# A change to a kernel

A Trainium2 kernel in Tile for eight cores. Each change is traced through the code before it is run; then its result is given, and at the end why.

## The inputs

From the reference program:

~~~python
kernel_name = 'mk_flamingo_gated_d1_seqx_r8_827809'
~~~

The reference program's inputs, by name, type and shape, before any split over the cores:

~~~text
x: bfloat16 [16, 256, 128]
ctx_1024: bfloat16 [16, 1601, 128]
g_xattn: bfloat16 [1]
g_ffn: bfloat16 [1]
L0_xattn_ln_g: bfloat16 [128]
L0_xattn_ln_b: bfloat16 [128]
L0_xattn_cln_g: bfloat16 [128]
L0_xattn_cln_b: bfloat16 [128]
L0_xattn_Wq: bfloat16 [128, 1024]
L0_xattn_Wkv: bfloat16 [128, 128]
L0_xattn_Wo: bfloat16 [1024, 128]
L0_xattn_Wff1: bfloat16 [128, 1024]
L0_xattn_Wff2: bfloat16 [512, 128]
L0_ffn_router_w: bfloat16 [8, 128]
L0_ffn_w1: bfloat16 [8, 128, 512]
L0_ffn_w2: bfloat16 [8, 512, 128]
~~~

## The kernel

This version passes the check below.

~~~python
from collections import deque
import concourse.bass as bass
import concourse.tile as tile
from concourse import mybir
from concourse.masks import make_identity
BF = mybir.dt.bfloat16
F32 = mybir.dt.float32
I32 = mybir.dt.int32
U32 = mybir.dt.uint32
AF = mybir.ActivationFunctionType
OP = mybir.AluOpType
AX = mybir.AxisListType
ET = mybir.EngineType
EPS = 1e-5
def input_shard_spec():
    c = ("core_a", "core_b", "hbm")
    return {"x": (c, None, None), "ctx_1024": (c, None, None)}
def kernel(tc, ins, outs):
    nc = tc.nc
    out = outs[0]
    V, A, G, PE = nc.vector, nc.scalar, nc.gpsimd, nc.tensor
    x, ctx = ins["x"], ins["ctx_1024"]
    with (
        tc.sbuf_pool(name="const", bufs=1) as cp,
        tc.sbuf_pool(name="work", bufs=2) as wp,
        tc.sbuf_pool(name="ptile", bufs=4) as ptp,
        tc.psum_pool(name="ps_s", bufs=2) as ps_s,
        tc.psum_pool(name="ps_o", bufs=2) as ps_o,
        tc.psum_pool(name="ps_m", bufs=2) as ps_m,
        tc.manual_schedule(engines={ET.PE, ET.Activation, ET.DVE, ET.Pool}),
    ):
        xs = cp.tile([128, 2, 2, 128], BF, name="xs")
        cx = cp.tile([128, 2, 12, 128], BF, name="cx")
        cxt = cp.tile([128, 128], BF, name="cxt")
        cxl = cp.tile([2, 128], BF, name="cxl")
        wq = cp.tile([128, 1024], BF, name="wq")
        wkk = cp.tile([128, 128], BF, name="wkk")
        wk2 = cp.tile([128, 128], BF, name="wk2")
        wo = cp.tile([128, 8, 128], BF, name="wo")
        wf1 = cp.tile([128, 1024], BF, name="wf1")
        wf2 = cp.tile([128, 4, 128], BF, name="wf2")
        rw = cp.tile([8, 128], BF, name="rw")
        w1 = cp.tile([128, 8, 512], BF, name="w1")
        w2 = cp.tile([128, 8, 4, 128], BF, name="w2")
        cvec = cp.tile([128, 4], BF, name="cvec")
        ident = cp.tile([128, 128], BF, name="ident")
        gg = cp.tile([128, 2], BF, name="gg")
        def cmain(b):
            return ctx[b, 0:1536, :].rearrange("(p t) d -> p t d", t=12)
        make_identity(nc, ident[:])
        nc.sync.dma_start(out=xs[:, 0], in_=x[0].rearrange("(j p) d -> p j d", j=2))
        nc.sync.dma_start(out=cx[:, 0, 0:4], in_=cmain(0)[:, 0:4])
        for i, n in enumerate(("ln_g", "ln_b", "cln_g", "cln_b")):
            nc.scalar.dma_start(out=cvec[:, i : i + 1], in_=ins["L0_xattn_" + n][:].rearrange("(p o) -> p o", o=1))
        nc.sync.dma_start(out=wkk[:, 0:128], in_=ins["L0_xattn_Wkv"][:, :])
        nc.sync.dma_start(out=wq[:], in_=ins["L0_xattn_Wq"][:, :])
        nc.sync.dma_start(out=cx[:, 0, 4:12], in_=cmain(0)[:, 4:12])
        for b in range(2):
            nc.sync.dma_start(out=cxt[b * 64 : (b + 1) * 64, :], in_=ctx[b, 1536:1600, :])
        nc.sync.dma_start(out=cxl[:], in_=ctx[:, 1600, :])
        nc.sync.dma_start(out=xs[:, 1], in_=x[1].rearrange("(j p) d -> p j d", j=2))
        nc.sync.dma_start(out=cx[:, 1], in_=cmain(1))
        G.dma_start(out=gg[:, 0:1], in_=ins["g_xattn"][:].partition_broadcast(128))
        G.dma_start(out=gg[:, 1:2], in_=ins["g_ffn"][:].partition_broadcast(128))
        nc.sync.dma_start(out=rw[:], in_=ins["L0_ffn_router_w"][:, :])
        nc.sync.dma_start(out=wf1[:], in_=ins["L0_xattn_Wff1"][:, :])
        nc.sync.dma_start(out=wo[:], in_=ins["L0_xattn_Wo"][:, :].rearrange("(c p) d -> p c d", p=128))
        nc.sync.dma_start(out=wf2[:], in_=ins["L0_xattn_Wff2"][:, :].rearrange("(c p) d -> p c d", p=128))
        nc.sync.dma_start(out=w1[:], in_=ins["L0_ffn_w1"][:, :, :].rearrange("e d h -> d e h"))
        for e in range(8):
            nc.sync.dma_start(out=w2[:, e], in_=ins["L0_ffn_w2"][e].rearrange("(c p) d -> p c d", p=128))
        cv32 = cp.tile([128, 4], F32, name="cv32")
        tg = cp.tile([128, 2], F32, name="tg")
        qT = cp.tile([128, 2, 2, 8, 128], BF, name="qT")
        kT = [cp.tile([128, 1536], BF, name=f"kT{b}") for b in range(2)]
        ktt = [cp.tile([128, 64], BF, name=f"ktt{b}") for b in range(2)]
        ktl = [cp.tile([128, 2], BF, name=f"ktl{b}") for b in range(2)]
        va = [cp.tile([128, 12, 65], BF, name=f"va{b}") for b in range(2)]
        vt = [cp.tile([128, 65], BF, name=f"vt{b}") for b in range(2)]
        vl = [cp.tile([128, 65], F32, name=f"vl{b}") for b in range(2)]
        iota = cp.tile([128, 8], F32, name="iota")
        half_neg = cp.tile([128, 1], F32, name="half_neg")
        G.memset(half_neg[:], -0.5)
        for b in range(2):
            G.memset(va[b][:, :, 64:65], 1.0)
            G.memset(vt[b][:, 64:65], 1.0)
            G.memset(vl[b][:, 64:65], 1.0)
            G.memset(ktl[b][:], 0.0)
        for e in range(8):
            G.memset(iota[:, e : e + 1], float(e))
        def ln_stats(srcs, np_=128, eps=EPS, between=None):
            T = len(srcs)
            st = wp.tile([128, T, 6], F32, name="ln_st", tag=f"ln_st{T}")
            mv = wp.tile([128, T, 2], F32, name="ln_mv", tag=f"ln_mv{T}", bufs=4)
            rs = wp.tile([128, T], F32, name="ln_rs", tag=f"ln_rs{T}", bufs=4)
            for t, src in enumerate(srcs):
                V.bn_stats(st[:np_, t], src)
            if between:
                between()
            for t in range(T):
                V.bn_aggr(mv[:np_, t], st[:np_, t])
            vv = wp.tile([128, T], F32, name="ln_vv", tag=f"ln_vv{T}")
            V.tensor_scalar_add(vv[:np_], mv[:np_, :, 1], eps)
            G.tensor_tensor(out=rs[:np_], in0=vv[:np_], in1=half_neg[:np_].to_broadcast([np_, T]), op=OP.pow)
            return mv, rs
        def ln_out(eng, z, src, st, t, np_=128):
            mv, rs = st
            if eng is V:
                V.tensor_scalar(out=z, in0=src, scalar1=mv[:np_, t, 0:1], scalar2=rs[:np_, t : t + 1], op0=OP.subtract, op1=OP.mult)
            else:
                nm = wp.tile([128, 1], F32, name="ln_nm", bufs=4)
                G.tensor_scalar(out=nm[:np_], in0=mv[:np_, t, 0:1], scalar1=rs[:np_, t : t + 1], scalar2=-1.0, op0=OP.mult, op1=OP.mult)
                G.tensor_scalar(out=z, in0=src, scalar1=rs[:np_, t : t + 1], scalar2=nm[:np_], op0=OP.mult, op1=OP.add)
        def affine(eng, dst, src, k):
            if eng is A:
                A.activation(out=dst, in_=src, func=AF.Identity, scale=cv32[:, k : k + 1], bias=cv32[:, k + 1 : k + 2])
            else:
                V.tensor_scalar(out=dst, in0=src, scalar1=cv32[:, k : k + 1], scalar2=cv32[:, k + 1 : k + 2], op0=OP.mult, op1=OP.add)
        def copy(eng, dst, src):
            if eng is A:
                A.activation(out=dst, in_=src, func=AF.Copy)
            else:
                V.tensor_copy(dst, src)
        stats = {}
        xnT = cp.tile([128, 2, 2, 128], BF, name="xnT")
        zx = [cp.tile([128, 2, 128], BF, name=f"zx{b}") for b in range(2)]
        zc = [cp.tile([128, 12, 128], BF, name=f"zc{b}") for b in range(2)]
        cnT = [cp.tile([128, 1536], BF, name=f"cnT{b}") for b in range(2)]
        def x_tr(b, j, eng=V):
            pt = ps_m.tile([128, 128], BF, name="pt", tag="m")
            PE.transpose(pt[:], zx[b][:, j], ident[:])
            affine(eng, xnT[:, b, j], pt[:], 0)
        def scaled(eng, dst, src):
            if eng is A:
                A.activation(out=dst, in_=src, func=AF.Copy, scale=0.125)
            else:
                V.tensor_scalar(out=dst, in0=src, scalar1=0.125, scalar2=None, op0=OP.mult)
        def q_proj(b, j, c, engs=(V,)):
            n = 4 // len(engs)
            for k, eng in enumerate(engs):
                pq = ps_m.tile([128, n, 128], F32, name="pq", tag="m")
                for i in range(n):
                    cc = 4 * c + k * n + i
                    PE.matmul(pq[:, i], lhsT=wq[:, cc * 128 : (cc + 1) * 128], rhs=xnT[:, b, j], start=True, stop=True)
                scaled(eng, qT[:, b, j, 4 * c + k * n : 4 * c + (k + 1) * n], pq[:])
        def kv_tr(b, t0, T, eng=V):
            pt = ps_m.tile([128, 4, 128], BF, name="pt4", tag="m")
            for t in range(T):
                PE.transpose(pt[:, t], zc[b][:, t0 + t], ident[:])
            affine(eng, cnT[b][:, t0 * 128 : (t0 + T) * 128], pt[:, 0:T].rearrange("p j t -> p (j t)"), 2)
        def k_mm(b, t0, T, eng=V):
            pk = ps_m.tile([128, 512], F32, name="pk", tag="m")
            PE.matmul(pk[:, 0 : T * 128], lhsT=wk2[:], rhs=cnT[b][:, t0 * 128 : (t0 + T) * 128], start=True, stop=True)
            copy(eng, kT[b][:, t0 * 128 : (t0 + T) * 128], pk[:, 0 : T * 128])
        def v_mm(b, t0, T, eng=V):
            pv = ps_m.tile([128, 4, 64], F32, name="pv", tag="m")
            for t in range(T):
                PE.matmul(pv[:, t], lhsT=cnT[b][:, (t0 + t) * 128 : (t0 + t + 1) * 128], rhs=wkk[:, 64:128], start=True, stop=True)
            copy(eng, va[b][:, t0 : t0 + T, 0:64], pv[:, 0:T])
        zt = cp.tile([128, 128], BF, name="zt")
        zl = cp.tile([2, 128], BF, name="zl")
        cnt = cp.tile([128, 2, 128], BF, name="cnt")
        cnl = cp.tile([128, 2, 128], BF, name="cnl")
        def tail_ln():
            stats["t"] = ln_stats([cxt[:]])
            stats["l"] = ln_stats([cxl[:]], 2)
        def tail_out():
            ln_out(V, zt[:], cxt[:], stats["t"], 0)
            ln_out(V, zl[:], cxl[:], stats["l"], 0, 2)
        def tail_tr():
            pt = ps_m.tile([128, 130], BF, name="ptt", tag="m")
            PE.transpose(pt[:, 0:128], zt[:], ident[:])
            PE.transpose(pt[:, 128:130], zl[:], ident[0:2, 0:2])
            for b in range(2):
                affine(V, cnt[:, b, 0:64], pt[:, b * 64 : (b + 1) * 64], 2)
                affine(V, cnl[:, b, 0:1], pt[:, 128 + b : 129 + b], 2)
                G.tensor_copy(cnt[:, b, 64:128], cnt[:, b, 0:64])
                G.tensor_copy(cnl[:, b, 1:128], cnl[:, b, 0:1].to_broadcast([128, 127]))
        def tail_mm(b):
            pk = ps_m.tile([128, 256], F32, name="pkt", tag="m")
            PE.matmul(pk[:, 0:64], lhsT=wk2[:], rhs=cnt[:, b, 0:64], start=True, stop=True)
            PE.matmul(pk[:, 64:65], lhsT=wk2[:], rhs=cnl[:, b, 0:1], start=True, stop=True)
            PE.matmul(pk[:, 128:192], lhsT=cnt[:, b, :], rhs=wkk[:, 64:128], start=True, stop=True)
            PE.matmul(pk[:, 192:256], lhsT=cnl[:, b, :], rhs=wkk[:, 64:128], start=True, stop=True)
            V.tensor_copy(ktt[b][:], pk[:, 0:64])
            V.tensor_copy(ktl[b][0:64, 0:1], pk[0:64, 64:65])
            V.tensor_copy(ktl[b][64:128, 1:2], pk[64:128, 64:65])
            V.tensor_copy(vt[b][:, 0:64], pk[:, 128:192])
            V.tensor_copy(vl[b][:, 0:64], pk[:, 192:256])
        oi = [cp.tile([128, 16, 65], F32, name=f"oi{i}") for i in range(2)]
        base = [cp.tile([128, 16, 65], F32, name=f"base{i}") for i in range(2)]
        on = [cp.tile([128, 16, 64], BF, name=f"on{q}") for q in range(4)]
        plast = [cp.tile([128, 16], F32, name=f"pl{q}") for q in range(4)]
        rec = cp.tile([128, 4, 16, 1], F32, name="rec")
        def qcols(q, c, half):
            return qT[64 * half : 64 * half + 64, q // 2, q % 2, 4 * c : 4 * c + 4, :].rearrange("p h t -> p (h t)")
        def heads(t, c, half):
            return t[:, 8 * c + half : 8 * c + half + 7 : 2]
        def p_last(q):
            ps = ps_m.tile([128, 16], F32, name="psl", tag="m")
            for h in range(8):
                PE.matmul(ps[:, 2 * h : 2 * h + 2], lhsT=qT[:, q // 2, q % 2, h, :], rhs=ktl[q // 2][:], start=True, stop=True)
            A.activation(out=plast[q][:], in_=ps[:], func=AF.Exp)
            bc = plast[q][:].rearrange("p (h o) -> p h o", o=1).to_broadcast([128, 16, 65])
            G.tensor_mul(base[q % 2][:], bc, vl[q // 2][:].rearrange("p (o d) -> p o d", o=1).to_broadcast([128, 16, 65]))
        def finish_heads(q, c, os_, extra=None):
            tmp = [wp.tile([128, 4, 65], F32, name="otmp", bufs=4) for _ in range(2)]
            for half in range(2):
                V.tensor_add(tmp[half][:], heads(oi[q % 2], c, half), os_[half][:])
            for half in range(2):
                r = heads(rec[:, q], c, half)
                V.reciprocal(r, tmp[half][:, :, 64:65])
                eng = V if q == 3 and c == 1 and half == 0 else G
                eng.tensor_mul(heads(on[q], c, half), tmp[half][:, :, 0:64], r.to_broadcast([128, 4, 64]))
        class Tail:
            def __init__(self, q):
                self.q = q
            def qk(self, s):
                kt = ktt[self.q // 2]
                for c in range(2):
                    for half in range(2):
                        PE.matmul(s[64 * c : 64 * c + 64, half * 512 : (half + 1) * 512], lhsT=kt[64 * half : 64 * half + 64, :], rhs=qcols(self.q, c, half), start=True, stop=True)
            def pv(self, p):
                self.part(p, 0)
                return lambda: self.part(p, 1)
            def part(self, p, c):
                q = self.q
                os_ = [ps_m.tile([128, 4, 65], F32, name="om", tag="m") for _ in range(2)]
                r = slice(64 * c, 64 * c + 64)
                for half in range(2):
                    for i in range(4):
                        k = half * 4 + i
                        PE.matmul(os_[half][:, i], lhsT=p[r, k * 128 : (k + 1) * 128], rhs=vt[q // 2][r, :], start=i == 0, stop=True, skip_group_check=True)
                if q == 0 and c == 0:
                    finish_heads(q, c, os_)
                else:
                    for half in range(2):
                        V.tensor_add(heads(oi[q % 2], c, half), heads(base[q % 2], c, half), os_[half][:])
        class Main:
            def __init__(self, q, c, t, os_):
                self.q, self.c, self.t, self.os = q, c, t, os_
            def qk(self, s):
                b = self.q // 2
                for half in range(2):
                    PE.matmul(s[:, half * 512 : (half + 1) * 512], lhsT=kT[b][64 * half : 64 * half + 64, self.t * 128 : (self.t + 1) * 128], rhs=qcols(self.q, self.c, half), start=True, stop=True)
            def pv(self, p):
                q, c, t = self.q, self.c, self.t
                if t == 0:
                    self.os.extend(ps_o.tile([128, 4, 65], F32, name="o", tag="o") for _ in range(2))
                for half in range(2):
                    o = self.os[half]
                    for i in range(4):
                        k = half * 4 + i
                        PE.matmul(o[:, i], lhsT=p[:, k * 128 : (k + 1) * 128], rhs=va[q // 2][:, t], start=t == 0 and i == 0, stop=t == 11, skip_group_check=True)
                if t == 11:
                    if q == 0 and c == 0:
                        for half in range(2):
                            V.tensor_copy(heads(oi[0], c, half), self.os[half][:])
                    else:
                        finish_heads(q, c, self.os)
        def quarter(q):
            steps = []
            for c in range(2):
                os_ = []
                steps += [Main(q, c, t, os_) for t in range(12)]
            steps.insert(20 if q == 0 else 6, Tail(q))
            return steps
        table = {}
        def at(i, fn):
            table.setdefault(i, []).append(fn)
        def run_attention(steps):
            ps = []
            n = len(steps)
            rest = None
            for i in range(n + 2):
                if i < n:
                    s = ps_s.tile([128, 1024], F32, name="s", tag="s")
                    steps[i].qk(s)
                    p = ptp.tile([128, 1024], BF, name="p", tag="p")
                    A.activation(out=p[:], in_=s[:], func=AF.Exp)
                    ps.append(p)
                if rest:
                    rest()
                rest = steps[i - 2].pv(ps[i - 2]) if i >= 2 else None
                for fn in table.pop(i, ()):
                    fn()
            assert not table
        aT = cp.tile([128, 4, 512], BF, name="aT")
        fft = [cp.tile([128, 512], F32, name=f"fft{c}") for c in range(2)]
        def ff_gate(c):
            pg = ps_m.tile([128, 512], F32, name="pg", tag="m")
            PE.matmul(pg[:], lhsT=wf1[:, 512 + c * 128 : 512 + (c + 1) * 128], rhs=xnT[:].rearrange("p b j t -> p (b j t)"), start=True, stop=True)
            t = fft[c % 2]
            A.activation(out=t[:], in_=pg[:], func=AF.Tanh, scale=0.5)
            V.scalar_tensor_tensor(out=t[:], in0=t[:], scalar=1.0, in1=pg[:], op0=OP.add, op1=OP.mult)
        def ff_h(c):
            ph = ps_m.tile([128, 512], F32, name="ph", tag="m")
            PE.matmul(ph[:], lhsT=wf1[:, c * 128 : (c + 1) * 128], rhs=xnT[:].rearrange("p b j t -> p (b j t)"), start=True, stop=True)
            V.scalar_tensor_tensor(out=aT[:, c], in0=fft[c % 2][:], scalar=0.5, in1=ph[:], op0=OP.mult, op1=OP.mult)
        x2 = cp.tile([128, 4, 128], F32, name="x2")
        zT = cp.tile([128, 4, 128], BF, name="zT")
        cw = cp.tile([128, 4, 8], F32, name="cw")
        wr = cp.tile([128, 8], BF, name="wr")
        oT = [cp.tile([128, 8, 128], BF, name=f"oT{q}") for q in range(2)]
        z2 = [cp.tile([128, 128], BF, name=f"z2{q}") for q in range(2)]
        def consts2():
            prw = ps_m.tile([128, 8], BF, name="prw", tag="m")
            PE.transpose(prw[:], rw[:], ident[0:8, 0:8])
            V.tensor_copy(wr[:], prw[:])
            A.activation(out=tg[:], in_=gg[:], func=AF.Tanh)
        def o_tr(q, g):
            pt = ps_m.tile([128, 4, 128], BF, name="pto", tag="m")
            for i in range(4):
                c = g * 4 + i
                PE.transpose(pt[:, i], on[q][:, 2 * c : 2 * c + 2, :].rearrange("p h d -> p (h d)"), ident[:])
            V.tensor_copy(oT[q % 2][:, g * 4 : (g + 1) * 4], pt[:])
        def o_proj(q):
            po = ps_m.tile([128, 128], F32, name="po", tag="m")
            for c in range(4):
                PE.matmul(po[:], lhsT=aT[:, c, q * 128 : (q + 1) * 128], rhs=wf2[:, c], start=c == 0, stop=False)
            for c in range(8):
                PE.matmul(po[:], lhsT=oT[q % 2][:, c], rhs=wo[:, c], start=False, stop=c == 7)
            V.scalar_tensor_tensor(out=x2[:, q], in0=po[:], scalar=tg[:, 0:1], in1=xs[:, q // 2, q % 2], op0=OP.mult, op1=OP.add)
        def x2_ln(q):
            stats[q] = ln_stats([x2[:, q]])
        def x2_out(q):
            ln_out(V, z2[q % 2][:], x2[:, q], stats[q], 0)
        def z_tr(q):
            pt = ps_m.tile([128, 128], BF, name="ptz", tag="m")
            PE.transpose(pt[:], z2[q % 2][:], ident[:])
            V.tensor_copy(zT[:, q], pt[:])
        rt = {}
        def router_a(q):
            pr = ps_m.tile([128, 8], F32, name="pr", tag="m")
            lg = wp.tile([128, 8], F32, name="lg")
            mx = wp.tile([128, 8], F32, name="mx")
            ix = wp.tile([128, 8], U32, name="ix")
            fx = wp.tile([128, 8], F32, name="fx")
            e = wp.tile([128, 8], F32, name="re")
            t = wp.tile([128, 8], F32, name="rt")
            k = wp.tile([128, 8], F32, name="rk")
            sm = wp.tile([128, 4], F32, name="rsm")
            rt[q] = (lg, fx, e, t, k, sm)
            PE.matmul(pr[:], lhsT=zT[:, q], rhs=wr[:], start=True, stop=True)
            V.tensor_copy(lg[:], pr[:])
            V.max(mx[:], lg[:])
            V.max_index(ix[:], mx[:], lg[:])
            V.tensor_copy(fx[:], ix[:])
            V.tensor_scalar(out=lg[:], in0=lg[:], scalar1=mx[:, 0:1], scalar2=None, op0=OP.subtract)
        def router_b(q):
            lg, fx, e, t, k, sm = rt[q]
            A.activation(out=t[:], in_=lg[:], func=AF.Tanh, scale=0.5)
            V.tensor_scalar(out=e[:], in0=t[:], scalar1=-1.0, scalar2=1.0, op0=OP.mult, op1=OP.add)
            V.reciprocal(e[:], e[:])
            V.scalar_tensor_tensor(out=e[:], in0=t[:], scalar=1.0, in1=e[:], op0=OP.add, op1=OP.mult)
            V.tensor_scalar(out=k[:], in0=iota[:], scalar1=fx[:, 0:1], scalar2=None, op0=OP.is_equal)
            V.scalar_tensor_tensor(out=k[:], in0=iota[:], scalar=fx[:, 1:2], in1=k[:], op0=OP.is_equal, op1=OP.add)
            V.tensor_mul(t[:], k[:], e[:])
            V.tensor_reduce(out=sm[:, 0:1], in_=e[:], axis=AX.X, op=OP.add)
            V.tensor_reduce(out=sm[:, 1:2], in_=t[:], axis=AX.X, op=OP.add)
            V.scalar_tensor_tensor(out=sm[:, 2:3], in0=sm[:, 0:1], scalar=1e-9, in1=sm[:, 1:2], op0=OP.mult, op1=OP.add)
            V.reciprocal(sm[:, 3:4], sm[:, 2:3])
            V.tensor_scalar(out=cw[:, q], in0=t[:], scalar1=sm[:, 3:4], scalar2=tg[:, 1:2], op0=OP.mult, op1=OP.mult)
        def post(q, i):
            at(i, lambda: o_tr(q, 0))
            at(i + 1, lambda: o_tr(q, 1))
            at(i + 2, lambda: o_proj(q))
            at(i + 3, lambda: x2_ln(q))
            at(i + 4, lambda: x2_out(q))
            at(i + 6, lambda: z_tr(q))
            at(i + 7, lambda: router_a(q))
            at(i + 9, lambda: router_b(q))
        mine = [cp.tile([128, 128], BF, name=f"mine{q}") for q in range(4)]
        def moe(qs, between=()):
            n = len(qs)
            rhs = zT[:, qs[0] : qs[0] + n].rearrange("p q t -> p (q t)")
            per = 1 if n > 2 else 4 // n
            between = deque(between)
            pend = []
            def second(e, g):
                y = ps_o.tile([128, n, 128], F32, name="my", tag="o")
                for i in range(n):
                    for c in range(4):
                        PE.matmul(y[:, i], lhsT=g[:, c, i * 128 : (i + 1) * 128], rhs=w2[:, e, c], start=c == 0, stop=c == 3)
                for i in range(n):
                    dst = mine[qs[i]][:] if e == 7 else x2[:, qs[i]]
                    V.scalar_tensor_tensor(out=dst, in0=y[:, i], scalar=cw[:, qs[i], e : e + 1], in1=x2[:, qs[i]], op0=OP.mult, op1=OP.add)
            for e in range(8):
                g = wp.tile([128, 4, n * 128], BF, name="gl", tag=f"gl{n}", bufs=3)
                for hh in range(4 // (2 * per)) if per < 4 else range(1):
                    s = ps_s.tile([128, 2, 512], F32, name="mh", tag="s")
                    for bank in range(2 if per < 4 else 1):
                        for i in range(per):
                            c = (hh * 2 + bank) * per + i
                            PE.matmul(s[:, bank, i * n * 128 : (i + 1) * n * 128], lhsT=w1[:, e, c * 128 : (c + 1) * 128], rhs=rhs, start=True, stop=True)
                    if per == 4:
                        A.activation(out=g[:].rearrange("p c t -> p (c t)"), in_=s[:, 0], func=AF.Gelu)
                    else:
                        A.activation(out=g[:, hh * 2 * per : (hh + 1) * 2 * per].rearrange("p (k c) t -> p k (c t)", k=2), in_=s[:, :, 0 : per * n * 128], func=AF.Gelu)
                pend.append((e, g))
                if len(pend) > 1:
                    second(*pend.pop(0))
                if between:
                    between.popleft()()
            second(*pend.pop(0))
            while between:
                between.popleft()()
        def gather(q):
            every = cp.tile([128, 8, 128], BF, name=f"every{q}")
            with tc.collective(replica_groups=[list(range(8))], shared_outs=[every[:]], sems=1) as cc:
                (recv,) = cc.sems
                cc.remote_dma_broadcast_einops(every[:], mine[q][:], remote_sem=recv, repeat="R p f -> S p R f")
                cc.wait_inc(recv, 16, acquire=[every[:]])
            b, j = q // 2, q % 2
            dst = out[:, :, :].rearrange("(r b) (j p) d -> b j p r d", b=2, j=2)
            nc.sync.dma_start(out=dst[b, j], in_=every[:])
        EPS2 = EPS * EPS / (1.0 + EPS)
        def ctx_stats(b, t0, T):
            stats[b, t0] = ln_stats([cx[:, b, t0 + t] for t in range(T)])
        def ctx_out(b, t0, engs):
            for t, eng in enumerate(engs):
                ln_out(eng, zc[b][:, t0 + t], cx[:, b, t0 + t], stats[b, t0], t)
        warm = cp.tile([128, 512], BF, name="warm")
        V.memset(warm[:], 0.0)
        for _ in range(8):
            pw = ps_s.tile([128, 512], F32, name="pw", tag="s")
            PE.matmul(pw[:], lhsT=warm[:, 0:128], rhs=warm[:], start=True, stop=True)
        def gain_x():
            V.tensor_scalar(out=cv32[:, 0:1], in0=cvec[:, 0:1], scalar1=(1.0 + EPS) ** -0.5, scalar2=None, op0=OP.mult)
            V.tensor_copy(cv32[:, 1:2], cvec[:, 1:2])
        stx = ln_stats([xs[:, 0, 0], xs[:, 0, 1]], eps=EPS2)
        ctx_stats(0, 0, 2)
        gain_x()
        ln_out(V, zx[0][:, 0], xs[:, 0, 0], stx, 0)
        stats[0, 2] = ln_stats([cx[:, 0, 2], cx[:, 0, 3]], between=lambda: ctx_out(0, 0, (V, V)))
        V.tensor_copy(cv32[:, 2:4], cvec[:, 2:4])
        A.activation(out=wk2[:, 0:64], in_=wkk[:, 0:64], func=AF.Copy)
        A.activation(out=wk2[:, 64:128], in_=wkk[:, 0:64], func=AF.Copy)
        x_tr(0, 0, A)
        q_proj(0, 0, 0, (A, V))
        kv_tr(0, 0, 2, V)
        k_mm(0, 0, 2, A)
        ctx_out(0, 2, (V, V))
        kv_tr(0, 2, 2, A)
        v_mm(0, 0, 2, V)
        ctx_stats(0, 4, 4)
        ln_out(G, zx[0][:, 1], xs[:, 0, 1], stx, 1)
        def kv_group(b, t0, i, j, k):
            at(i, lambda: kv_tr(b, t0, 4))
            at(j, lambda: k_mm(b, t0, 4))
            at(k, lambda: v_mm(b, t0, 4))
        at(0, lambda: k_mm(0, 2, 2))
        at(0, lambda: ctx_out(0, 4, (V, V, G, G)))
        at(1, lambda: v_mm(0, 2, 2))
        kv_group(0, 4, 2, 3, 4)
        at(1, lambda: ctx_stats(0, 8, 4))
        at(3, lambda: ctx_out(0, 8, (V, G, G, G)))
        kv_group(0, 8, 6, 7, 8)
        at(9, lambda: q_proj(0, 0, 1))
        at(10, tail_ln)
        at(12, tail_out)
        at(14, tail_tr)
        at(15, lambda: tail_mm(0))
        at(16, lambda: x_tr(0, 1))
        at(17, lambda: p_last(0))
        at(18, lambda: [G.tensor_add(heads(oi[0], 0, half), heads(oi[0], 0, half), heads(base[0], 0, half)) for half in range(2)])
        at(18, lambda: q_proj(0, 1, 0))
        at(20, lambda: q_proj(0, 1, 1))
        at(24, lambda: p_last(1))
        at(25, consts2)
        def x1_stats():
            stats["x"] = ln_stats([xs[:, 1, 0], xs[:, 1, 1]], eps=EPS2)
        def x1_out():
            for j in range(2):
                ln_out(V, zx[1][:, j], xs[:, 1, j], stats["x"], j)
        at(16, x1_stats)
        at(19, x1_out)
        at(28, lambda: [x_tr(1, j) for j in range(2)])
        for g, (a, b, c, d, e) in enumerate(((27, 29, 31, 32, 35), (30, 36, 38, 40, 41), (37, 40, 43, 44, 45))):
            at(a, lambda g=g: ctx_stats(1, 4 * g, 4))
            at(b, lambda g=g: ctx_out(1, 4 * g, (V, V, G, G)))
            kv_group(1, 4 * g, c, d, e)
        at(42, lambda: tail_mm(1))
        for c in range(2):
            at(46 + c, lambda c=c: q_proj(1, 0, c))
            at(70 + 2 * c, lambda c=c: q_proj(1, 1, c))
        at(48, lambda: p_last(2))
        at(74, lambda: p_last(3))
        for c, i in enumerate((52, 54, 56, 60)):
            at(i, lambda c=c: ff_gate(c))
            at(i + 1, lambda c=c: ff_h(c))
        post(0, 62)
        post(1, 66)
        post(2, 78)
        run_attention(quarter(0) + quarter(1) + quarter(2) + quarter(3))
        moe([0, 1, 2], between=[lambda: (o_tr(3, 0), o_tr(3, 1)), lambda: (o_proj(3), x2_ln(3)), lambda: x2_out(3), lambda: z_tr(3), lambda: router_a(3), lambda: router_b(3)])
        for q in range(3):
            gather(q)
        moe([3])
        gather(3)
~~~

## The check

Each version is built for the chip and then run in the instruction-level simulator with its race detector on. The run must end, and the outputs must be finite and agree with the reference within bounds. A version can fail by a data race, a semaphore race, a deadlock, NaN or inf, wrong values, a read of memory that it has not written, or a refusal by the build. The simulator fills memory that was never written with NaN and refuses most reads of bytes that still belong to an earlier tile. Tile gives a tile its slot at its first write; tiles of one tag take their slots in the order in which the code first writes them, while other ready work may be reordered; a deadlock over slots is found when the kernel is built.

## Change 1, to the kernel above

~~~diff
--- before.py
+++ after.py
@@ -103,14 +103,16 @@
             V.tensor_scalar_add(vv[:np_], mv[:np_, :, 1], eps)
             G.tensor_tensor(out=rs[:np_], in0=vv[:np_], in1=half_neg[:np_].to_broadcast([np_, T]), op=OP.pow)
             return mv, rs
-        def ln_out(eng, z, src, st, t, np_=128):
+        def ln_out(z, src, st, t, np_=128):
             mv, rs = st
-            if eng is V:
-                V.tensor_scalar(out=z, in0=src, scalar1=mv[:np_, t, 0:1], scalar2=rs[:np_, t : t + 1], op0=OP.subtract, op1=OP.mult)
-            else:
-                nm = wp.tile([128, 1], F32, name="ln_nm", bufs=4)
-                G.tensor_scalar(out=nm[:np_], in0=mv[:np_, t, 0:1], scalar1=rs[:np_, t : t + 1], scalar2=-1.0, op0=OP.mult, op1=OP.mult)
-                G.tensor_scalar(out=z, in0=src, scalar1=rs[:np_, t : t + 1], scalar2=nm[:np_], op0=OP.mult, op1=OP.add)
+            V.tensor_scalar(out=z, in0=src, scalar1=mv[:np_, t, 0:1], scalar2=rs[:np_, t : t + 1], op0=OP.subtract, op1=OP.mult)
+        def ln_out_pool(zs, srcs, st, t0):
+            mv, rs = st
+            n = len(zs)
+            nm = wp.tile([128, n], F32, name="ln_nm", tag=f"ln_nm{n}")
+            G.scalar_tensor_tensor(out=nm[:], in0=mv[:, t0 : t0 + n, 0], scalar=-1.0, in1=rs[:, t0 : t0 + n], op0=OP.mult, op1=OP.mult)
+            for t in range(n):
+                G.tensor_scalar(out=zs[t], in0=srcs[t], scalar1=rs[:, t0 + t : t0 + t + 1], scalar2=nm[:, t : t + 1], op0=OP.mult, op1=OP.add)
         def affine(eng, dst, src, k):
             if eng is A:
                 A.activation(out=dst, in_=src, func=AF.Identity, scale=cv32[:, k : k + 1], bias=cv32[:, k + 1 : k + 2])
@@ -126,6 +128,9 @@
         zx = [cp.tile([128, 2, 128], BF, name=f"zx{b}") for b in range(2)]
         zc = [cp.tile([128, 12, 128], BF, name=f"zc{b}") for b in range(2)]
         cnT = [cp.tile([128, 1536], BF, name=f"cnT{b}") for b in range(2)]
+        mpool, opool, spool = (ps_m, "m"), (ps_o, "o"), (ps_s, "s")
+        def psum(p, shape, dt, name):
+            return p[0].tile(shape, dt, name=name, tag=p[1])
         def x_tr(b, j, eng=V):
             pt = ps_m.tile([128, 128], BF, name="pt", tag="m")
             PE.transpose(pt[:], zx[b][:, j], ident[:])
@@ -135,25 +140,25 @@
                 A.activation(out=dst, in_=src, func=AF.Copy, scale=0.125)
             else:
                 V.tensor_scalar(out=dst, in0=src, scalar1=0.125, scalar2=None, op0=OP.mult)
-        def q_proj(b, j, c, engs=(V,)):
+        def q_proj(b, j, c, engs=(V,), p=mpool):
             n = 4 // len(engs)
             for k, eng in enumerate(engs):
-                pq = ps_m.tile([128, n, 128], F32, name="pq", tag="m")
+                pq = psum(p, [128, n, 128], F32, "pq")
                 for i in range(n):
                     cc = 4 * c + k * n + i
                     PE.matmul(pq[:, i], lhsT=wq[:, cc * 128 : (cc + 1) * 128], rhs=xnT[:, b, j], start=True, stop=True)
                 scaled(eng, qT[:, b, j, 4 * c + k * n : 4 * c + (k + 1) * n], pq[:])
-        def kv_tr(b, t0, T, eng=V):
-            pt = ps_m.tile([128, 4, 128], BF, name="pt4", tag="m")
+        def kv_tr(b, t0, T, eng=V, p=mpool):
+            pt = psum(p, [128, 4, 128], BF, "pt4")
             for t in range(T):
                 PE.transpose(pt[:, t], zc[b][:, t0 + t], ident[:])
             affine(eng, cnT[b][:, t0 * 128 : (t0 + T) * 128], pt[:, 0:T].rearrange("p j t -> p (j t)"), 2)
-        def k_mm(b, t0, T, eng=V):
-            pk = ps_m.tile([128, 512], F32, name="pk", tag="m")
+        def k_mm(b, t0, T, eng=V, p=mpool):
+            pk = psum(p, [128, 512], F32, "pk")
             PE.matmul(pk[:, 0 : T * 128], lhsT=wk2[:], rhs=cnT[b][:, t0 * 128 : (t0 + T) * 128], start=True, stop=True)
             copy(eng, kT[b][:, t0 * 128 : (t0 + T) * 128], pk[:, 0 : T * 128])
-        def v_mm(b, t0, T, eng=V):
-            pv = ps_m.tile([128, 4, 64], F32, name="pv", tag="m")
+        def v_mm(b, t0, T, eng=V, p=mpool):
+            pv = psum(p, [128, 4, 64], F32, "pv")
             for t in range(T):
                 PE.matmul(pv[:, t], lhsT=cnT[b][:, (t0 + t) * 128 : (t0 + t + 1) * 128], rhs=wkk[:, 64:128], start=True, stop=True)
             copy(eng, va[b][:, t0 : t0 + T, 0:64], pv[:, 0:T])
@@ -165,8 +170,8 @@
             stats["t"] = ln_stats([cxt[:]])
             stats["l"] = ln_stats([cxl[:]], 2)
         def tail_out():
-            ln_out(V, zt[:], cxt[:], stats["t"], 0)
-            ln_out(V, zl[:], cxl[:], stats["l"], 0, 2)
+            ln_out(zt[:], cxt[:], stats["t"], 0)
+            ln_out(zl[:], cxl[:], stats["l"], 0, 2)
         def tail_tr():
             pt = ps_m.tile([128, 130], BF, name="ptt", tag="m")
             PE.transpose(pt[:, 0:128], zt[:], ident[:])
@@ -286,17 +291,22 @@
                     fn()
             assert not table
         aT = cp.tile([128, 4, 512], BF, name="aT")
-        fft = [cp.tile([128, 512], F32, name=f"fft{c}") for c in range(2)]
-        def ff_gate(c):
-            pg = ps_m.tile([128, 512], F32, name="pg", tag="m")
-            PE.matmul(pg[:], lhsT=wf1[:, 512 + c * 128 : 512 + (c + 1) * 128], rhs=xnT[:].rearrange("p b j t -> p (b j t)"), start=True, stop=True)
-            t = fft[c % 2]
-            A.activation(out=t[:], in_=pg[:], func=AF.Tanh, scale=0.5)
-            V.scalar_tensor_tensor(out=t[:], in0=t[:], scalar=1.0, in1=pg[:], op0=OP.add, op1=OP.mult)
-        def ff_h(c):
+        fg = [cp.tile([128, 512], F32, name=f"fg{c}") for c in range(2)]
+        fh = [cp.tile([128, 512], F32, name=f"fh{c}") for c in range(2)]
+        ft = [cp.tile([128, 512], F32, name=f"ft{c}") for c in range(2)]
+        def ff_mm(dst, c):
             ph = ps_m.tile([128, 512], F32, name="ph", tag="m")
             PE.matmul(ph[:], lhsT=wf1[:, c * 128 : (c + 1) * 128], rhs=xnT[:].rearrange("p b j t -> p (b j t)"), start=True, stop=True)
-            V.scalar_tensor_tensor(out=aT[:, c], in0=fft[c % 2][:], scalar=0.5, in1=ph[:], op0=OP.mult, op1=OP.mult)
+            V.tensor_copy(dst, ph[:])
+        def ff_gate(c):
+            ff_mm(fg[c % 2][:], 4 + c)
+            A.activation(out=ft[c % 2][:], in_=fg[c % 2][:], func=AF.Tanh, scale=0.5)
+        def ff_h(c):
+            ff_mm(fh[c % 2][:], c)
+        def ff_act(c):
+            G.tensor_mul(fh[c % 2][:], fh[c % 2][:], fg[c % 2][:])
+            G.scalar_tensor_tensor(out=ft[c % 2][:], in0=ft[c % 2][:], scalar=1.0, in1=fh[c % 2][:], op0=OP.add, op1=OP.mult)
+            G.tensor_scalar(out=aT[:, c], in0=ft[c % 2][:], scalar1=0.5, scalar2=None, op0=OP.mult)
         x2 = cp.tile([128, 4, 128], F32, name="x2")
         zT = cp.tile([128, 4, 128], BF, name="zT")
         cw = cp.tile([128, 4, 8], F32, name="cw")
@@ -324,7 +334,7 @@
         def x2_ln(q):
             stats[q] = ln_stats([x2[:, q]])
         def x2_out(q):
-            ln_out(V, z2[q % 2][:], x2[:, q], stats[q], 0)
+            ln_out(z2[q % 2][:], x2[:, q], stats[q], 0)
         def z_tr(q):
             pt = ps_m.tile([128, 128], BF, name="ptz", tag="m")
             PE.transpose(pt[:], z2[q % 2][:], ident[:])
@@ -350,6 +360,8 @@
         def router_b(q):
             lg, fx, e, t, k, sm = rt[q]
             A.activation(out=t[:], in_=lg[:], func=AF.Tanh, scale=0.5)
+        def router_c(q):
+            lg, fx, e, t, k, sm = rt[q]
             V.tensor_scalar(out=e[:], in0=t[:], scalar1=-1.0, scalar2=1.0, op0=OP.mult, op1=OP.add)
             V.reciprocal(e[:], e[:])
             V.scalar_tensor_tensor(out=e[:], in0=t[:], scalar=1.0, in1=e[:], op0=OP.add, op1=OP.mult)
@@ -370,6 +382,7 @@
             at(i + 6, lambda: z_tr(q))
             at(i + 7, lambda: router_a(q))
             at(i + 9, lambda: router_b(q))
+            at(i + 12, lambda: router_c(q))
         mine = [cp.tile([128, 128], BF, name=f"mine{q}") for q in range(4)]
         def moe(qs, between=()):
             n = len(qs)
@@ -417,9 +430,13 @@
         EPS2 = EPS * EPS / (1.0 + EPS)
         def ctx_stats(b, t0, T):
             stats[b, t0] = ln_stats([cx[:, b, t0 + t] for t in range(T)])
-        def ctx_out(b, t0, engs):
-            for t, eng in enumerate(engs):
-                ln_out(eng, zc[b][:, t0 + t], cx[:, b, t0 + t], stats[b, t0], t)
+        def ctx_out(b, t0, nv, np_):
+            src = [cx[:, b, t0 + t] for t in range(nv + np_)]
+            z = [zc[b][:, t0 + t] for t in range(nv + np_)]
+            if np_:
+                ln_out_pool(z[nv:], src[nv:], stats[b, t0], nv)
+            for t in range(nv):
+                ln_out(z[t], src[t], stats[b, t0], t)
         warm = cp.tile([128, 512], BF, name="warm")
         V.memset(warm[:], 0.0)
         for _ in range(8):
@@ -431,30 +448,29 @@
         stx = ln_stats([xs[:, 0, 0], xs[:, 0, 1]], eps=EPS2)
         ctx_stats(0, 0, 2)
         gain_x()
-        ln_out(V, zx[0][:, 0], xs[:, 0, 0], stx, 0)
-        stats[0, 2] = ln_stats([cx[:, 0, 2], cx[:, 0, 3]], between=lambda: ctx_out(0, 0, (V, V)))
+        ln_out(zx[0][:, 0], xs[:, 0, 0], stx, 0)
+        stats[0, 2] = ln_stats([cx[:, 0, 2], cx[:, 0, 3]], between=lambda: ctx_out(0, 0, 2, 0))
         V.tensor_copy(cv32[:, 2:4], cvec[:, 2:4])
         A.activation(out=wk2[:, 0:64], in_=wkk[:, 0:64], func=AF.Copy)
         A.activation(out=wk2[:, 64:128], in_=wkk[:, 0:64], func=AF.Copy)
         x_tr(0, 0, A)
-        q_proj(0, 0, 0, (A, V))
-        kv_tr(0, 0, 2, V)
-        k_mm(0, 0, 2, A)
-        ctx_out(0, 2, (V, V))
-        kv_tr(0, 2, 2, A)
+        q_proj(0, 0, 0, (A, V), p=spool)
+        kv_tr(0, 0, 2, V, p=opool)
+        k_mm(0, 0, 2, A, p=mpool)
+        ctx_out(0, 2, 2, 0)
+        stats[0, 4] = ln_stats([cx[:, 0, 4 + t] for t in range(4)], between=lambda: kv_tr(0, 2, 2, V, p=opool))
         v_mm(0, 0, 2, V)
-        ctx_stats(0, 4, 4)
-        ln_out(G, zx[0][:, 1], xs[:, 0, 1], stx, 1)
         def kv_group(b, t0, i, j, k):
             at(i, lambda: kv_tr(b, t0, 4))
             at(j, lambda: k_mm(b, t0, 4))
             at(k, lambda: v_mm(b, t0, 4))
         at(0, lambda: k_mm(0, 2, 2))
-        at(0, lambda: ctx_out(0, 4, (V, V, G, G)))
+        at(0, lambda: ctx_out(0, 4, 2, 2))
+        at(0, lambda: ctx_stats(0, 8, 4))
         at(1, lambda: v_mm(0, 2, 2))
         kv_group(0, 4, 2, 3, 4)
-        at(1, lambda: ctx_stats(0, 8, 4))
-        at(3, lambda: ctx_out(0, 8, (V, G, G, G)))
+        at(3, lambda: ctx_out(0, 8, 1, 3))
+        at(4, lambda: ln_out_pool([zx[0][:, 1]], [xs[:, 0, 1]], stx, 1))
         kv_group(0, 8, 6, 7, 8)
         at(9, lambda: q_proj(0, 0, 1))
         at(10, tail_ln)
@@ -472,13 +488,13 @@
             stats["x"] = ln_stats([xs[:, 1, 0], xs[:, 1, 1]], eps=EPS2)
         def x1_out():
             for j in range(2):
-                ln_out(V, zx[1][:, j], xs[:, 1, j], stats["x"], j)
+                ln_out(zx[1][:, j], xs[:, 1, j], stats["x"], j)
         at(16, x1_stats)
         at(19, x1_out)
         at(28, lambda: [x_tr(1, j) for j in range(2)])
         for g, (a, b, c, d, e) in enumerate(((27, 29, 31, 32, 35), (30, 36, 38, 40, 41), (37, 40, 43, 44, 45))):
             at(a, lambda g=g: ctx_stats(1, 4 * g, 4))
-            at(b, lambda g=g: ctx_out(1, 4 * g, (V, V, G, G)))
+            at(b, lambda g=g: ctx_out(1, 4 * g, 2, 2))
             kv_group(1, 4 * g, c, d, e)
         at(42, lambda: tail_mm(1))
         for c in range(2):
@@ -486,14 +502,15 @@
             at(70 + 2 * c, lambda c=c: q_proj(1, 1, c))
         at(48, lambda: p_last(2))
         at(74, lambda: p_last(3))
-        for c, i in enumerate((52, 54, 56, 60)):
+        for c, i in enumerate((49, 52, 55, 60)):
             at(i, lambda c=c: ff_gate(c))
             at(i + 1, lambda c=c: ff_h(c))
-        post(0, 62)
-        post(1, 66)
-        post(2, 78)
+            at(i + 4, lambda c=c: ff_act(c))
+        post(0, 65)
+        post(1, 69)
+        post(2, 80)
         run_attention(quarter(0) + quarter(1) + quarter(2) + quarter(3))
-        moe([0, 1, 2], between=[lambda: (o_tr(3, 0), o_tr(3, 1)), lambda: (o_proj(3), x2_ln(3)), lambda: x2_out(3), lambda: z_tr(3), lambda: router_a(3), lambda: router_b(3)])
+        moe([0, 1, 2], between=[lambda: (o_tr(3, 0), o_tr(3, 1)), lambda: (o_proj(3), x2_ln(3)), lambda: x2_out(3), lambda: z_tr(3), lambda: router_a(3), lambda: (router_b(3), router_c(3))])
         for q in range(3):
             gather(q)
         moe([3])
~~~

### Trace

1. The hunks, in order.
 - `ln_out` becomes VectorE-only. `ln_out_pool` is new: tag `ln_nm{n}`, `G.scalar_tensor_tensor`, then n `G.tensor_scalar`.
 - `psum(p, ...)`, with `mpool`/`opool`/`spool`, lets `q_proj`, `kv_tr`, `k_mm` and `v_mm` choose tag "m", "o" or "s".
 - `tail_out` has new call forms only.
 - `fft` is replaced by `fg`, `fh`, `ft` (six fp32 [128,512] tiles); `ff_mm` and `ff_act` are new.
 - `x2_out` has a new call form; `router_b` is split into `router_b` and `router_c` (at i+12).
 - `ctx_out(b, t0, nv, np_)` replaces the engine tuple.
 - The prologue uses tags "s" and "o", with `kv_tr(0,2,2)` inside `ln_stats(between=...)`.
 - `ctx_stats(0,8,4)` moves to step 0; `zx[0][:, 1]` is made at step 4.
 - The ff steps become (49,52,55,60) with act at +4; the posts become 65, 69, 80. `moe` calls `router_c(3)`.

2. `ln_out_pool` arithmetic: nm = (mean * -1) * rs, then z = src*rs + nm = (src-mean)*rs, the same as before. For `ctx_out(0, 8, 1, 3)`, nv=1, so t0=1 and n=3: `mv[:, 1:4, 0]` and `rs[:, 1:4]` are both [128,3], out [128,3]; `z[1:]` and `src[1:]` are tiles 9, 10, 11, paired with statistic columns 1, 2, 3. For `(0,4,2,2)` the Pool gets tiles 6, 7 with columns 2, 3. For stx the lists have one entry and t0=1. Indices agree.

3. Is the new Pool instruction legal? Operands `mv`, `rs`, `nm`, and later `ft`, `fh`, are all fp32 in SBUF at partition 0, so the PSUM ban does not touch them. The scalars are immediates -1.0 and 1.0. The Trainium skill does not say whether this op form exists on GpSimd; it only names other elementwise work there. This remains a small residual risk of refusal.

4. Statistic slots. T=2 has `ln_mv`/`ln_rs` bufs=4: stx slot 0, (0,0) slot 1, (0,2) slot 2, "x" at step 16 slot 3. stx is now read until step 4; nothing reuses slot 0. T=4: (0,4), (0,8), (1,0), (1,4), then (1,8) at step 37 takes the (0,4) slot, whose last reader was issued at step 0. `ln_vv4` and `ln_st4` have two slots, each consumed within its own `ln_stats`. `ln_nm2` is used four times over two slots, consumed by the same Pool stream. No wait points forward.

5. Prologue PSUM. "s" holds two 2-bank slots, "o" two banks, "m" two banks: 4+2+2 = 8, unchanged, since [128,2,128] fp32 (1 KiB) and [128,4,128] bf16 (1 KiB) are below their tags' size. `q_proj(0,0,0,(A,V), p=spool)` takes the two s slots after the warm-up `pw` tiles; ScalarE and VectorE read them before step 0. The two `pt4` tiles take both o slots, read by VectorE `affine`. The first `o` tiles come at `t == 0` in `pv`, i=2, with two tiles wanting both slots; both affines were issued long before.

6. Could the interleaving close a cycle in fixed engine order? VectorE: scaled, affine(0,0), ctx_out(0,2), four bn_stats, affine(0,2), bn_aggr, add, v copy. TensorE: x transpose, q matmuls, transposes(0,0), k_mm, transposes(0,2), v_mm. ScalarE: x affine, scaled, k copy. Transposes (0,2) need `zc[0][2:4]`, written by `ctx_out(0, 2, 2, 0)` before the bn_stats; affine(0,2) needs those transposes, which need only earlier work. "m" takes x `pt`, then `pk`, then `pv` in the first slot, freed by the ScalarE affine. Every wait points to an earlier program line, so the order drains.

7. Are constants ready? `gain_x()` writes columns 0:2 before x_tr, and `V.tensor_copy(cv32[:, 2:4], ...)` precedes both kv_tr calls. `wk2` is filled before k_mm.

8. Attention deadlines for batch 0. `qk` at step 0 reads kT columns 0:128 from k_mm(0,0,2). Step 2 reads tile 2, from step 0's k_mm(0,2,2). Step 4 reads tile 4 from step 3; step 8 reads tile 8 from step 7. `pv` lags by two: tile 2 at i=4 after v_mm at 1; tile 4 at i=6 after 4; tile 8 at i=10 after 8. `zc` tiles 4..7 are issued at 0, read at 2; tiles 8..11 at 3, read at 6. Stats (0,8) at 0 are before ctx_out at 3. `zx[0][:, 1]` is written at 4 and read by x_tr(0,1) at 16.

9. Feed-forward arithmetic: gate columns (4+c)*128 = 512+c*128, as before. `fh` = h*g, `ft` = (tanh(g/2)+1)*h*g, `aT` = half of it. This equals the old 0.5*(tanh+1)*g*h. In-place forms are same-element on fp32. GpSimd reads the SBUF copies rather than PSUM, which the Trainium skill's PSUM rules require.

10. Reuse in `fg/fh/ft[c%2]`: c=0 at 49, 50, act 53; c=1 at 52, 53, act 56; c=2 gate at 55 is after act 53; c=2 act 59; c=3 gate at 60 is after act 56; c=3 act 64. `o_proj(0)` is at 67, after all four aT blocks. xnT is complete after step 28. Order holds across all parities.

11. Space: three pairs of 2 KiB replace one pair, +8 KiB per partition. The large tiles come to about 125 KiB in const, 8 KiB in ptile and under 25 KiB in work, far from 208 KiB.

12. Posts. q=0: 65..74, c at 77. q=1: 69..78, c at 81. q=2: 80..89, c at 92. The steps number 100 and the loop runs to 101, so `assert not table` holds. `on[2]` is finished at i=76 (step 74 + 2), before o_tr at 80. `oT[0]` is rewritten at 80 after o_proj(0) at 67; `z2[0]` at 84 after z_tr(0) at 71.

13. Does the split hold router slots too long? Tags have two slots. q=0 is live 72..77 and q=1 76..81, exactly two. q=2 begins at 87, after both ended. q=3 in `moe` runs router_a as the fifth callback, after c(1). `t` is written by ScalarE in `router_b` and read in `router_c`, same names through `rt[q]`. `cw` for q 0..2 exists before `moe([0,1,2])`; for q=3 the sixth callback runs b then c, before `moe([3])`.

14. Pool queue additions: ff_act waits for VectorE copies and a ScalarE tanh issued three or more steps earlier, so the `otmp` releases by Pool behind it cannot block their own producers. Every `ln_out` caller has dropped the engine argument, and no `fft` reader is left.

15. Weighing: no read precedes its writer, no slot waits on a later line and the values are unchanged. The riskiest new access is the "o" reuse by `kv_tr`, closed by `affine` being issued before `self.os.extend` at i=2. The only open point is the acceptance of `G.scalar_tensor_tensor` from step 3. The forecast is a pass.

Verdict before the run: it passes the check (chance of passing: 86 in 100).

### Result

The version was refused by the build.

~~~text
ValueError: I-347: Engine Pool is invalid for TensorScalarPtr instruction. Must be DVE. A scalar_tensor_tensor runs only on the Vector engine (DVE), and the compiler refuses the program. Use nc.vector.scalar_tensor_tensor
~~~

## Trying a fix

Step 3 left this refusal open: I-347 names Pool as invalid for TensorScalarPtr, so `G.scalar_tensor_tensor` is refused. Both uses, `nm` in `ln_out_pool` and `ft` in `ff_act`, need forms Pool accepts. `tensor_mul` and `tensor_scalar` keep both computations on Pool.

~~~diff
--- before.py
+++ after.py
@@ -111,7 +111,7 @@
             n = len(zs)
             nm = wp.tile([128, n], F32, name="ln_nm", tag=f"ln_nm{n}")
-            G.scalar_tensor_tensor(out=nm[:], in0=mv[:, t0 : t0 + n, 0], scalar=-1.0, in1=rs[:, t0 : t0 + n], op0=OP.mult, op1=OP.mult)
+            G.tensor_mul(nm[:], mv[:, t0 : t0 + n, 0], rs[:, t0 : t0 + n])
             for t in range(n):
-                G.tensor_scalar(out=zs[t], in0=srcs[t], scalar1=rs[:, t0 + t : t0 + t + 1], scalar2=nm[:, t : t + 1], op0=OP.mult, op1=OP.add)
+                G.tensor_scalar(out=zs[t], in0=srcs[t], scalar1=rs[:, t0 + t : t0 + t + 1], scalar2=nm[:, t : t + 1], op0=OP.mult, op1=OP.subtract)
         def affine(eng, dst, src, k):
             if eng is A:
@@ -306,6 +306,6 @@
         def ff_act(c):
             G.tensor_mul(fh[c % 2][:], fh[c % 2][:], fg[c % 2][:])
-            G.scalar_tensor_tensor(out=ft[c % 2][:], in0=ft[c % 2][:], scalar=1.0, in1=fh[c % 2][:], op0=OP.add, op1=OP.mult)
-            G.tensor_scalar(out=aT[:, c], in0=ft[c % 2][:], scalar1=0.5, scalar2=None, op0=OP.mult)
+            G.tensor_scalar(out=ft[c % 2][:], in0=ft[c % 2][:], scalar1=1.0, scalar2=0.5, op0=OP.add, op1=OP.mult)
+            G.tensor_mul(aT[:, c], ft[c % 2][:], fh[c % 2][:])
         x2 = cp.tile([128, 4, 128], F32, name="x2")
         zT = cp.tile([128, 4, 128], BF, name="zT")
~~~

No `G.scalar_tensor_tensor` is left. `nm` is now mean*rs, and src*rs - nm gives the same normalised value; `aT` is (tanh+1)*0.5 times h*g. Instruction counts, tiles and slots do not change, and `G.tensor_mul` from fp32 into bf16 already occurs in `finish_heads`. The small risks are `OP.subtract` as second operation on Pool and a fault elsewhere in the change that the refusal hid. A pass is likely. Chance of passing: 90 in 100.

The patched version passed the check.

The message names the form and not the line, so it covers both calls. The pass bears out that they were the fault and that nothing in the change behind them fails the check; it was not run on a chip. This is a cure: the work stays on Pool, with as many instructions as before, and no overlap or part of the change is given up. `OP.subtract` as second operation was accepted. No other `G.scalar_tensor_tensor` is printed. The two hunks were not tested apart.

## Why change 1 failed

The rule that decides the case comes from the message: a `scalar_tensor_tensor` is built for the Vector engine alone. Immediate scalars such as -1.0 and 1.0 do not exempt it.

Before the change, every `scalar_tensor_tensor` in the kernel was issued on `V`, while `G` computed with `tensor_scalar`, `tensor_tensor`, `tensor_mul`, `tensor_add` and `tensor_copy`. That choice of engine protected these lines.

On a chip. The build refuses this version, so no program exists and nothing reaches a chip.

The trace in hindsight. Step 3 went wrong. It took the operands and scalars of both lines together, asked "Is the new Pool instruction legal?", tested memory space, dtype, start partition and the kind of scalar, and left the op form as "a small residual risk of refusal". Step 15 repeated it as the one open point and still forecast a pass.

A search of the passing kernel would have shown `scalar_tensor_tensor` only on `V`: in `ff_gate`, `ff_h`, `o_proj`, `router_b` and `moe`. The old Pool branch of `ln_out` formed the same product, mean times rs times -1, with `G.tensor_scalar` and two scalars. That is a sign rather than proof. Step 9 came back to the second instance, in `ff_act`, checking its algebra and its operands' memory but not the engine.

Steps 4 and 10, on the statistic slots and on the reuse of `fg`, `fh` and `ft`, hold. The patched version keeps those tiles and slots, and it passed.

To carry over. When a change moves an operation to GpSimd or fuses two into one there, check that this instruction form is accepted on that engine, not only its operands' memory and dtype. `scalar_tensor_tensor` is refused on Pool even with immediate scalars.
